# A change to a kernel

A Trainium2 kernel in Tile for eight cores. Each change is traced through the code before it is run; then its result is given, and at the end why.

## The inputs

From the reference program:

~~~python
kernel_name = 'mk_prb_d2_jaxref_r8_179cee'
~~~

The reference program's inputs, by name, type and shape, before any split over the cores:

~~~text
L0_attn_x: bfloat16 [4, 1024, 128]
L0_attn_w_kv_down: bfloat16 [128, 128]
L0_attn_w_kv_up: bfloat16 [128, 2048]
L0_attn_w_q: bfloat16 [128, 1024]
L0_attn_w_out: bfloat16 [1024, 128]
L0_ffn_w_gate: bfloat16 [352, 128]
L0_ffn_w_up: bfloat16 [352, 128]
L0_ffn_w_down: bfloat16 [128, 352]
L1_attn_wq: bfloat16 [128, 128]
L1_attn_bq: bfloat16 [128]
L1_attn_wk: bfloat16 [128, 128]
L1_attn_bk: bfloat16 [128]
L1_attn_wv: bfloat16 [128, 128]
L1_attn_bv: bfloat16 [128]
L1_attn_wo: bfloat16 [128, 128]
L1_attn_bo: bfloat16 [128]
L1_attn_rel_bias: bfloat16 [32, 16]
L1_ffn_W1: bfloat16 [512, 128]
L1_ffn_b1: bfloat16 [512]
L1_ffn_W2: bfloat16 [128, 512]
L1_ffn_b2: bfloat16 [128]
~~~

## The kernel

This version passes the check below. Parts that the changes do not touch are left out, as marked.

~~~python
import numpy as np
from concourse import bass, mybir
from concourse.libnrt import (
    PhysicalAddress,
    get_dma_mask_from_physical,
    logical_to_physical_core_id,
    TRN2_NUM_CORES_PER_NODE as NODE,
)
AF = mybir.ActivationFunctionType
ALU = mybir.AluOpType
AX = mybir.AxisListType
F32, F16, BF, U32, I32 = (mybir.dt.float32, mybir.dt.float16, mybir.dt.bfloat16, mybir.dt.uint32, mybir.dt.int32)
GROUPS = [list(range(8))]
NEG = -1.0e30
S8 = float(np.sqrt(8.0))
# ... lines 16 to 38 left out
def _n_engines(arm, src, dst):
    return bin(get_dma_mask_from_physical(_phys(arm, src), _phys(arm, dst))).count("1")
def _buckets():
    r = np.arange(-127, 257)
    n = r
    nf = np.maximum(n, 1).astype(np.float32)
    large = 16 + (np.log(nf / np.float32(16)) / np.float32(np.log(8.0)) * np.float32(16)).astype(np.int32)
    large = np.minimum(large, 31)
    return np.maximum(np.where(n < 16, n, large), 0)
def kernel(tc, ins, outs):
    nc = tc.nc
    out = outs[0]
    mm = nc.tensor.matmul
    V, A, G = nc.vector, nc.scalar, nc.gpsimd
    import ml_dtypes
    eye = np.eye(128)
    kk, qq = np.meshgrid(np.arange(128), np.arange(128), indexing="ij")
    mT = np.where(kk > qq, NEG, 0.0)
    c_f32 = nc.inline_tensor(eye.astype(np.float32), name="c_eye32")
    c_f16 = nc.inline_tensor(eye.astype(np.float16), name="c_eye16")
    c_flip = nc.inline_tensor(eye[::-1].astype(np.float16), name="c_flip")
    c_bf = nc.inline_tensor(np.concatenate([eye, mT, mT.T], 1).astype(ml_dtypes.bfloat16), name="c_bf")
    sel = np.zeros((128, 8, 128))
    for p in range(2):
        for h in range(8):
            sel[64 * p + h, h, :] = 1.0
    c_sel = nc.inline_tensor(sel.astype(np.float16), name="c_sel")
    bk = _buckets()
# ... lines 67 to 78 stand in the diff
    kR[0] = 1.0
    for r in range(3):
        qR[:, 1 + r, : 128 * (r + 1)] = 1.0
# ... lines 82 to 91 stand in the diff
    from contextlib import ExitStack
    with ExitStack() as es:
        cp = es.enter_context(tc.sbuf_pool(name="cp", bufs=1))
        wk2 = es.enter_context(tc.sbuf_pool(name="wk2", bufs=2))
        dr = es.enter_context(tc.tile_pool(name="dr", bufs=1, space=bass.MemoryType.DRAM))
        def T(shape, dt, name, tag=None):
            return cp.tile(shape, dt, name=name, tag=tag or name)
        pid_s = nc.sync.partition_id()
        h_s = pid_s % 2
        pid_v = nc.vector.partition_id()
        h_v = pid_v % 2
        xb = T([128, 8, 128], BF, "xb")
        xsrc = ins["L0_attn_x"][:, :, :].rearrange("b (t p) c -> p (b t) c", p=128)
        nc.sync.dma_start(out=xb[:, 0:4, :], in_=xsrc[:, 0:4, :])
# ... lines 106 to 108 left out
        wkvd = T([128, 128], BF, "wkvd")
        nc.scalar.dma_start(out=wkvd[:], in_=ins["L0_attn_w_kv_down"][:, :])
        wq0 = T([128, 512], BF, "wq0")
        nc.scalar.dma_start(out=wq0[:], in_=ins["L0_attn_w_q"][:, :])
        wkv = T([128, 2, 512], BF, "wkv")
# ... lines 114 to 116 left out
        cbf = T([128, 3, 128], BF, "cbf")
# ... lines 118 to 121 left out
        id32 = T([128, 128], F32, "id32")
        nc.sync.dma_start(out=id32[:], in_=c_f32[:, :])
        wgu = T([88, 4, 128], BF, "wgu")
        nc.sync.dma_start(out=wgu[:, 0:2, :], in_=ins["L0_ffn_w_gate"][:, :].rearrange("(a p) c -> p a c", p=88))
        nc.sync.dma_start(out=wgu[:, 2:4, :], in_=ins["L0_ffn_w_up"][:, :].rearrange("(a p) c -> p a c", p=88))
        wdn = T([128, 176], BF, "wdn")
        nc.sync.dma_start(out=wdn[:], in_=ins["L0_ffn_w_down"][:, :])
        wo0 = T([128, 4, 128], BF, "wo0")
        nc.sync.dma_start(out=wo0[:], in_=ins["L0_attn_w_out"][:, :].rearrange("(c p) n -> p c n", p=128))
        wl1raw = {}
        for nm in ("wq", "wk", "wv", "wo"):
            wl1raw[nm] = T([128, 128], BF, "l1" + nm)
            nc.sync.dma_start(out=wl1raw[nm][:], in_=ins["L1_attn_" + nm][:, :])
        rb = T([32, 16], BF, "rb")
        nc.sync.dma_start(out=rb[:], in_=ins["L1_attn_rel_bias"][:, :])
        coh = T([32, 384], BF, "coh")
        nc.sync.dma_start(out=coh[:], in_=c_oh[:, :])
        flip = T([128, 128], F16, "flip")
# ... lines 140 to 151 stand in the diff
        nc.sync.dma_start(out=bqk[:, 0, :], in_=ins["L1_attn_bq"][:].unsqueeze(0))
        nc.sync.dma_start(out=bqk[:, 1, :], in_=ins["L1_attn_bk"][:].unsqueeze(0))
        wt1 = T([128, 4, 128], BF, "w1w")
        nc.sync.dma_start(out=wt1[:], in_=ins["L1_ffn_W1"][:, :].rearrange("(c p) n -> p c n", p=128))
        wt2 = T([128, 4, 128], BF, "w2w")
        nc.sync.dma_start(out=wt2[:], in_=ins["L1_ffn_W2"][:, :].rearrange("p (c n) -> p c n", c=4))
        b1 = T([128, 4], BF, "b1")
        bvc = T([128, 1], BF, "bvc")
        bob2 = T([1, 2, 128], BF, "bob2")
        with nc.allow_non_contiguous_dma(reason="bias columns"):
            nc.sync.dma_start(out=b1[:], in_=ins["L1_ffn_b1"][:].rearrange("(c p) -> p c", p=128))
            nc.sync.dma_start(out=bvc[:], in_=ins["L1_attn_bv"][:].unsqueeze(1))
        nc.sync.dma_start(out=bob2[:, 0, :], in_=ins["L1_attn_bo"][:].unsqueeze(0))
        nc.sync.dma_start(out=bob2[:, 1, :], in_=ins["L1_ffn_b2"][:].unsqueeze(0))
        rx = T([128, 8, 128], F16, "rx")
        gat = T([128, 8, 4, 128], BF, "gat")
        V.memset(gat[:], 0.0)
        ones32 = T([128, 128], F32, "ones32")
        G.memset(ones32[:], 1.0)
        mneg = [T([128, 128], F16, f"mneg{i}") for i in range(2)]
        for i in range(2):
            G.memset(mneg[i][:], 0.0)
        v0 = T([128, 8, 8, 65], F16, "v0")
        G.memset(v0[:, :, :, 64:65], 1.0)
        v1 = T([128, 8, 16, 32], F16, "v1")
        V.memset(v1[:], 0.0)
        G.memset(v1[:, :, :, 8:9], 1.0)
        mpad = [T([128, 2, 2, 4, 32], F16, f"mpad{i}") for i in range(2)]
        for i in range(2):
            G.memset(mpad[i][:], 0.0)
        def ln_stats(src, n, nm):
            st = T([128, n, 6], F32, nm + "st")
            mv = T([128, n, 2], F32, nm + "mv")
            for t in range(n):
                V.bn_stats(out=st[:, t, :], in_=src(t))
                V.bn_aggr(out=mv[:, t, :], in_=st[:, t, :])
            v = T([128, n], F32, nm + "v")
            V.tensor_scalar(out=v[:], in0=mv[:, :, 1], scalar1=1e-5, scalar2=None, op0=ALU.add)
            yi = T([128, n], I32, nm + "yi")
            V.tensor_scalar(out=yi[:], in0=v[:].bitcast(I32), scalar1=1, scalar2=None, op0=ALU.arith_shift_right)
            V.tensor_scalar(out=yi[:], in0=yi[:], scalar1=-1.0, scalar2=float(0x5F3759DF), op0=ALU.mult, op1=ALU.add)
            cur = yi[:].bitcast(F32)
            a = T([128, n], F32, nm + "a")
            for it in range(2):
                r = T([128, n], F32, f"{nm}r{it}")
                V.scalar_tensor_tensor(out=a[:], in0=cur, scalar=-0.5, in1=cur, op0=ALU.mult, op1=ALU.mult)
                V.tensor_tensor(out=a[:], in0=a[:], in1=v[:], op=ALU.mult)
                V.scalar_tensor_tensor(out=r[:], in0=a[:], scalar=1.5, in1=cur, op0=ALU.add, op1=ALU.mult)
                cur = r[:]
            return mv, r
        def quant(x3, P, nb, out3, nm):
# ... lines 203 to 205 left out
            def scale():
                am = T([P, nb], F32, nm + "am")
                V.tensor_reduce(out=am[:], in_=x3, axis=AX.X, op=ALU.max, apply_absolute_value=True)
                V.tensor_scalar(out=sc[:], in0=am[:], scalar1=float(np.float32(1.0 / 6.0)), scalar2=1e-12, op0=ALU.mult, op1=ALU.max)
                rc = T([P, nb], F32, nm + "rc")
                V.tensor_scalar(out=rc[:], in0=sc[:], scalar1=1.0 + 2.0**-22, scalar2=None, op0=ALU.mult)
                V.reciprocal(rc[:], rc[:])
                G.tensor_tensor(out=y[:], in0=x3, in1=bc(rc[:]), op=ALU.mult)
            def round_():
                K = wk2.tile([P, nb, 16], F32, tag="qK", name=nm + "K")
                V.tensor_scalar(out=K[:].bitcast(U32), in0=y[:].bitcast(U32), scalar1=EXPMASK, scalar2=None, op0=ALU.bitwise_and)
                V.tensor_scalar(out=K[:], in0=K[:], scalar1=1.0, scalar2=1.5 * 2.0**22, op0=ALU.max, op1=ALU.mult)
                V.tensor_tensor(out=y[:], in0=y[:], in1=K[:], op=ALU.add)
                G.tensor_tensor(out=y[:], in0=y[:], in1=K[:], op=ALU.subtract)
                G.tensor_tensor(out=out3, in0=y[:], in1=bc(sc[:]), op=ALU.mult)
            return scale, round_
        blk = lambda i: slice(128 * i, 128 * i + 128)
        def warm(o):
            n = o.shape[-1]
            mm(o, wq0[:, 0:128], wq0[:, 0:n], start=True, stop=True)
        with tc.collective(replica_groups=GROUPS, shared_outs=[rx[:], gat[:]], sems=5) as cc:
# ... lines 227 to 247 left out
            def norm0(n):
                mv, r = stats[n]
                for t in range(4):
                    V.tensor_scalar(out=xn16[:, 4 * n + t, :], in0=xb[:, 4 * n + t, :], scalar1=mv[:, t, 0:1], scalar2=r[:, t : t + 1], op0=ALU.subtract, op1=ALU.mult)
                for t in range(4):
                    G.tensor_scalar(out=xn[:, 4 * n + t, :], in0=xb[:, 4 * n + t, :], scalar1=mv[:, t, 0:1], scalar2=r[:, t : t + 1], op0=ALU.subtract, op1=ALU.mult)
            half = lambda n: slice(512 * n, 512 * n + 512)
            def front_t(n):
                pt = small("pxT", F16)
                for t in range(4):
                    nc.tensor.transpose(pt[:, blk(t)], xn16[:, 4 * n + t, :], id16[:])
                A.copy(out=xnT[:, half(n)], in_=pt[:, 0:512])
            def front_l(n):
                p = small("plat", tag="po")
                mm(p[:], wkvd[:], xnT[:, half(n)], start=True, stop=True)
                V.tensor_copy(latT[:, half(n)], p[:])
            def front_q(n, c):
                p = big("pq")
                for d in range(2):
                    mm(p[:, half(d)], wq0[:, blk(c + d)], xnT[:, half(n)], start=True, stop=True)
                A.mul(qT[:, c : c + 2, half(n)], p[:].rearrange("p (c n) -> p c n", c=2), 0.125)
            def front_k(n, c, eng):
                p = big("pk")
                for d in range(2):
                    mm(p[:, half(d)], wkv[:, 0, blk(c + d)], latT[:, half(n)], start=True, stop=True)
                (V.tensor_copy if eng is V else A.copy)(out=kT[:, c : c + 2, half(n)], in_=p[:].rearrange("p (c n) -> p c n", c=2))
            def front_v(t, eng):
                p = big("pv")
                for d in range(2):
                    mm(p[:, half(d)], latT[:, blk(t + d)], wkv[:, 1, :], start=True, stop=True)
                (V.tensor_copy if eng is V else A.copy)(out=v0[:, t : t + 2, :, 0:64], in_=p[:].rearrange("p (t h d) -> p t h d", t=2, h=8))
            def rows(par):
                return slice(64 * par, 64 * par + 64)
            def normalise(j, po, par, hs):
                V.reciprocal(rcs[:, j, 4 * par : 4 * par + 4], po[:, :, 64])
                V.tensor_tensor(out=o16s[j][:].rearrange("p a b d -> p (a b) d")[:, hs, :], in0=po[:, :, 0:64], in1=rcs[:, j, 4 * par : 4 * par + 4].unsqueeze(2).to_broadcast([128, 4, 64]), op=ALU.mult)
# ... lines 284 to 295 left out
            def true_max(j):
                mp = wk2.tile([128, 8, 8], F32, tag="mp", name="mp")
                for b in range(j + 1):
                    for par in range(2):
                        bl = true_banks(j, par)[b]
                        tl = big("s")
                        if b == 0:
                            mm(tl[:, 0:512], idbf, mskN.unsqueeze(1).to_broadcast([128, 4, 128]), start=True, stop=False)
                        for n, (h, i) in enumerate(bl):
                            mm(tl[:, blk(n)], qT[rows(par), h // 2, blk(j)], kT[rows(par), h // 2, blk(i)], start=(b > 0 and n == 0), stop=(n == 3))
                        t3 = tl[:, 0:512].rearrange("p (n k) -> p n k", n=4)
                        if b == 0:
                            V.tensor_reduce(out=mp[:, par::2, j], in_=t3, axis=AX.X, op=ALU.max)
                        else:
                            for n, (h, i) in enumerate(bl):
                                V.tensor_reduce(out=mp[:, h, i : i + 1], in_=tl[:, blk(n)], axis=AX.X, op=ALU.max)
# ... lines 312 to 315 left out
            def true_exp(j, mt):
                o16s[j] = wk2.tile([128, 2, 4, 64], F16, tag="o16", name="o16")
                for par in range(2):
# ... lines 319 to 321 left out
                    for b in range(j + 1):
                        bl = true_banks(j, par)[b]
                        tl = big("st")
                        if b == 0:
                            mm(tl[:, 0:512], idbf, mskT.unsqueeze(1).to_broadcast([128, 4, 128]), start=True, stop=False)
                        for n, (h, i) in enumerate(bl):
                            mm(tl[:, blk(n)], kT[rows(par), h // 2, blk(i)], qT[rows(par), h // 2, blk(j)], start=(b > 0 and n == 0), stop=False)
                        for n, (h, i) in enumerate(bl):
                            mm(tl[:, blk(n)], csel[rows(par), h, :], mt[rows(par), :], start=False, stop=(n == 3))
                        pu = wk2.tile([128, 512], BF, tag="put", bufs=8, name="put")
                        A.activation(pu[:], tl[:, 0:512], AF.Exp)
                        for n in range(4):
                            pus[bl[n]] = pu[:, blk(n)]
                    for c in range(4):
                        h = 2 * c + par
                        for i in range(j + 1):
                            mm(po3[:, c, :], pus[(h, i)], v0[:, i, h, :], start=(i == 0), stop=(i == j))
                    normalise(j, po3, par, slice(par, 8, 2))
                transpose_o(j)
            def transpose_o(j):
                p = small("poT", F16)
                for c in range(4):
                    nc.tensor.transpose(p[:, blk(c)], o16s[j][:, c // 2, 2 * (c % 2) : 2 * (c % 2) + 2, :].rearrange("p a b -> p (a b)") , id16[:])
# ... lines 345 to 347 left out
            def unit(j, c):
                w = 128 * (j + 1)
                tl = [big("st") for _ in range(2)]
                warm(tl[0][:, 0:512])
                for i in range(j + 1):
                    for par in range(2):
                        mm(tl[par][:, blk(i)], kT[rows(par), c, blk(i)], qT[rows(par), c, blk(j)], start=(i % 4 == 0), stop=(i % 4 == 3 or i == j))
                pu = pp0.tile([128, 2, w], BF, tag="pu", name="pu")
                for par in range(2):
                    h = 2 * c + par
                    A.activation(pu[:, par, :], tl[par][:, 0:w], AF.Exp, bias=nb[:, h : h + 1])
                G.affine_select(out=pu[:, :, 128 * j : w], in_=pu[:, :, 128 * j : w], pattern=[[0, 2], [1, 128]], compare_op=ALU.is_ge, fill=0.0, base=0, channel_multiplier=-1)
                pend.append((j, c, pu))
            def drain(n=0):
                while len(pend) > n:
                    j, c, pu = pend.pop(0)
# ... lines 364 to 368 left out
                    for par in range(2):
                        h = 2 * c + par
                        for i in range(j + 1):
                            mm(po3[:, 2 * (c % 2) + par, :], pu[:, par, blk(i)], v0[:, i, h, :], start=(i == 0), stop=(i == j))
                    if c % 2:
                        a = c // 2
                        normalise(j, po3, a, slice(4 * a, 4 * a + 4))
                    if c == 3:
                        late.append(j)
            late = []
            def attend(*todo):
                for j, c, *work in todo:
# ... lines 381 to 384 left out
                    if late and late[0] < j and c:
                        transpose_o(late.pop(0))
            def finish0(j):
                pf = small("pf")
                for c in range(4):
                    mm(pf[:, 0:128], oT[:, j, blk(c)], wo0[:, c, :], start=(c == 0), stop=False)
                for a in range(2):
                    mm(pf[:, 0:128], hqT[:, a, blk(j)], wdT[:, a, :], start=False, stop=(a == 1))
                V.tensor_copy(tx[:, j, :], pf[:, 0:128])
                G.tensor_tensor(out=xs[:, j, :], in0=xb[:, j, :], in1=tx[:, j, :], op=ALU.add)
# ... lines 395 to 405 left out
            def ffn_wdt():
                p = small("pwd", F16)
                for a in range(2):
                    nc.tensor.transpose(p[0:88, blk(a)], wdq[:, 88 * a : 88 * a + 88], id16[:])
# ... lines 410 to 416 left out
            def ffn_xt(n):
                xqT = fx["xqT", n] = wk2.tile([128, 512], F32, tag="xqT", bufs=1, name="xqT")
                p = small("pxq")
                for t in range(4):
                    nc.tensor.transpose(p[:, blk(t)], fx["xq", n][:, t, :], id32[:])
                V.tensor_copy(xqT[:], p[:])
                fx["hid", n] = wk2.tile([128, 4, 176], F32, tag="hid", bufs=1, name="hid")
            def ffn_gu(n, t):
# ... lines 425 to 427 left out
                for d in range(2):
                    mm(p3[:, d, 0:352], xqT[:, blk(t + d)], wguT[:], start=True, stop=True)
                th = wk2.tile([128, 2, 176], F32, tag="th", name="th")
                A.activation(th[:], p3[:, :, 0:176], AF.Tanh, scale=0.5)
                sg = wk2.tile([128, 2, 176], F32, tag="sg", name="sg")
                V.scalar_tensor_tensor(out=sg[:], in0=th[:], scalar=1.0, in1=p3[:, :, 0:176], op0=ALU.add, op1=ALU.mult)
                V.scalar_tensor_tensor(out=hid[:, t : t + 2, :], in0=sg[:], scalar=0.5, in1=p3[:, :, 176:352], op0=ALU.mult, op1=ALU.mult)
            def ffn_h(n):
                hq = fx["hq", n] = wk2.tile([128, 4, 176], F16, tag="hq", bufs=1, name="hq")
                fx["qh", n] = quant(fx["hid", n][:].rearrange("p a (n s) -> p (a n) s", s=16), 128, 44, hq[:].rearrange("p a (n s) -> p (a n) s", s=16), f"qh{n}")
                fx["qh", n][0]()
            def ffn_ht(n, a):
                p = small("phq", F16)
                for t in range(4):
# ... lines 442 to 448 stand in the diff
            def l1_weight(nm):
                p = small("pw" + nm, BF)
# ... lines 451 to 458 stand in the diff
                    wl1[nm] = T([128, 128], BF, "t" + nm)
                    V.tensor_copy(wl1[nm][:], p[:, 0:128])
            tab = T([128, 16, 2, 128], F16, "tab")
            tabx = T([128, 16, 128], F16, "tabx")
            def l1_tables():
                p = small("pvec")
                mm(p[0:16, 0:384], rb[:], coh[:], start=True, stop=True)
                vec = T([16, 384], F16, "vec")
                V.tensor_copy(vec[:], p[0:16, 0:384])
                vd = dr.tile([16, 384], F16, name="vd")
                nc.sync.dma_start(out=vd[:], in_=vec[:])
                with nc.allow_non_contiguous_dma(reason="Toeplitz"):
                    for b_, x0 in ((0, 0), (1, 128)):
                        src = bass.AP(tensor=vd[:].tensor, offset=vd[:].offset + x0, ap=[[1, 128], [384, 16], [1, 128]])
                        nc.sync.dma_start(out=tab[:, :, b_, :], in_=src)
                    for r in range(4):
                        nc.sync.dma_start(
                            out=kLt[1 + r : 2 + r, :, :, 9 + r : 10 + r].rearrange("r g i o -> r (g i) o"),
# ... lines 477 to 484 stand in the diff
                def codes():
                    s1 = T([128, 1], F32, nm + "s1")
                    V.tensor_reduce(out=s1[:], in_=w[:].rearrange("p a b -> p (a b)"), axis=AX.X, op=ALU.add, apply_absolute_value=True)
                    p = small("pt" + nm)
                    mm(p[:, 0:1], ones32[:], s1[:], start=True, stop=True)
                    th = T([128, 2], F32, nm + "th")
                    V.tensor_scalar(out=th[:, 0:1], in0=p[:, 0:1], scalar1=1.0 / 65536.0, scalar2=1e-8, op0=ALU.mult, op1=ALU.max)
                    V.tensor_scalar(out=th[:, 0:1], in0=th[:, 0:1], scalar1=0.5, scalar2=None, op0=ALU.mult)
                    V.tensor_scalar(out=th[:, 1:2], in0=th[:, 0:1], scalar1=-1.0, scalar2=None, op0=ALU.mult)
                    V.tensor_scalar(out=a[:], in0=w[:], scalar1=th[:, 0:1], scalar2=None, op0=ALU.is_gt)
                    V.scalar_tensor_tensor(out=a[:], in0=w[:], scalar=th[:, 1:2], in1=a[:], op0=ALU.is_lt, op1=ALU.subtract)
                def turn():
                    p = small("pu" + nm, BF)
                    for c in range(4):
                        nc.tensor.transpose(p[:, blk(c)], a[:, c, :], idbf)
                    wts[nm] = T([128, 4, 128], BF, nm + "t")
                    V.tensor_scalar(out=wts[nm][:].rearrange("p a b -> p (a b)"), in0=p[:, 0:512], scalar1=-1.0, scalar2=None, op0=ALU.mult)
# ... lines 502 to 504 left out
            def l1_consts():
                b1f = wts["b1f"] = T([128, 4], F32, "b1f")
                G.tensor_copy(b1f[:], b1[:])
                p = small("pcr")
                mm(p[0:1, 0:128], bvc[:], wl1["wo"][:], start=True, stop=True)
                crow = wts["crow"] = T([1, 128], F32, "crow")
                V.tensor_tensor(out=crow[:], in0=p[0:1, 0:128], in1=bob2[:, 0, :], op=ALU.add)
                V.tensor_tensor(out=crow[:], in0=crow[:], in1=bob2[:, 1, :], op=ALU.add)
            nb = T([128, 8], F32, "nb")
            run = lambda f, *a: (lambda: f(*a))
            with order():
# ... lines 516 to 524 left out
                front_k(0, 2, A)
                mg0 = true_max(0)
                front_v(0, A)
# ... lines 528 to 534 left out
                V.tensor_scalar(out=dg[:], in0=id32[0:8, 0:8], scalar1=cmin[:, 0:1], scalar2=None, op0=ALU.mult)
                front_t(1)
                p = small("pcb")
                mm(p[:, 0:8], ones32[0:8, :], dg[:], start=True, stop=True)
                V.tensor_scalar(out=nb[:], in0=p[:, 0:8], scalar1=SHIFT, scalar2=None, op0=ALU.add)
                front_v(2, V)
                true_exp(0, mt0)
                attend(
# ... lines 543 to 553 left out
                    (3, 3, run(front_v, 6, A)),
# ... lines 555 to 566 left out
                    (7, 0, lambda: fx["qh", 1][1](), run(l1_weight, "wo"), tern1[0]),
# ... lines 568 to 576 left out
            w1t, w2t, b1f, crow = wts["w1"], wts["w2"], wts["b1f"], wts["crow"]
# ... lines 578 to 582 left out
            V.scalar_tensor_tensor(out=bad[:], in0=ext[:, 1:2], scalar=RC_LO, in1=bad[:], op0=ALU.is_lt, op1=ALU.add)
            p = small("pbad")
            mm(p[0:1, 0:1], bad[:], ones32[:, 0:1], start=True, stop=True)
# ... lines 586 to 598 left out
            def big1(name="d", dt=F32):
                return ps1.tile([128, 1024 if dt == F32 else 2048], dt, tag="d", bufs=3, name=name)
            def misc(name, dt=F32):
                return ps1.tile([128, 512 if dt == F32 else 1024], dt, tag="m", bufs=1, name=name)
            x1 = T([128, 8, 128], F32, "x1", "x32")
            xm16 = T([128, 8, 128], F16, "xm16", "x16")
            xmT = T([128, 1024], F16, "xmT", "xT")
            q1 = T([128, 2, 4, 512], F16, "q1", "qT")
            k1 = T([128, 4, 1024], F16, "k1", "kT")
            g1 = T([128, 4, 512], BF, "g1")
            qaug = {}
            def ln1():
                mv, r = ln_stats(lambda t: x1[:, t, :], 8, "ln1")
                nmr = T([128, 8], F32, "nmr")
                V.scalar_tensor_tensor(out=nmr[:], in0=mv[:, :, 0], scalar=-1.0, in1=r[:], op0=ALU.mult, op1=ALU.mult)
                for t in range(4):
                    V.tensor_scalar(out=xm16[:, t, :], in0=x1[:, t, :], scalar1=mv[:, t, 0:1], scalar2=r[:, t : t + 1], op0=ALU.subtract, op1=ALU.mult)
                    A.activation(xm16[:, 4 + t, :], x1[:, 4 + t, :], AF.Identity, scale=r[:, 4 + t : 5 + t], bias=nmr[:, 4 + t : 5 + t])
                for n in range(2):
                    pt = (misc if n else big1)("pxmT", F16)
# ... lines 619 to 642 stand in the diff
                    mm(p[:, 512 * d : 512 * d + 512], w1t[:, c + d, :], xmT[:, 0:512], start=True, stop=True)
                for d in range(2):
                    A.activation(g1[:, c + d, :], p[:, 512 * d : 512 * d + 512], AF.Gelu, bias=b1f[:, c + d : c + d + 1])
            def values1():
                p = big1("pv1")
                for t in range(8):
                    mm(p[:, blk(t)], xmT[:, blk(t)], wl1["wv"][:], start=(t % 4 == 0), stop=(t % 4 == 3))
                A.copy(out=v1[:, :, :, 0:8], in_=p[:].rearrange("p (t h d) -> p t h d", t=8, h=16))
            def rw(i):
                return slice(32 * i, 32 * i + 32)
            def rw2(u):
                return slice(64 * u, 64 * u + 64)
            def sub(t, h):
                return tab[:, h, 1, :] if t else tabx[:, h, :]
            steps = [(tp, g) for tp in range(2) for g in range(4)]
            dlist = [(s_, tt, v, n) for s_ in range(8) for v in range(2) for tt in range(2) for n in range(2)]
            alist = [(s_, kk, v) for s_ in range(8) for v in range(2) for kk in range(4)]
            mps, pts, po1, o16s1 = {}, {}, {}, {}
            def maxes(d):
                s_, tt, v, n = d
                tp, g = steps[s_]
                t = 2 * tp + tt
                if (tt, v, n) == (0, 0, 0):
                    mps[s_] = wk2.tile([128, 2, 4, 2], F32, tag="mp1", name="mp1")
                tl = big1()
                bd = {t: "d", (t - 1) % 8: "s"}
                hit = [k for k in bd if k // 4 == n]
                def scores():
# ... lines 671 to 681 stand in the diff
                V.tensor_reduce(out=mpad[s_ % 2][:, v, :, v::2, 8], in_=mps[s_][:, :, v::2, :], axis=AX.X, op=ALU.max, negate=True)
            def augment(s_, v):
                tp, g = steps[s_]
                p = misc("pma")
                mm(p[:, 0:256], id16[:], q1[:, v, g, 256 * tp : 256 * tp + 256], start=True, stop=False)
                for tt in range(2):
                    mm(p[:, blk(tt)], mpad[s_ % 2][:, v, tt].rearrange("p a b -> p (a b)"), id16[:], start=False, stop=(tt == 1))
                qa = qaug[s_, v] = wk2.tile([128, 256], F16, tag="qa", bufs=4, name="qa")
                A.copy(out=qa[:], in_=p[:, 0:256])
            def exps(a):
                s_, kk, v = a
                tp, g = steps[s_]
                t0 = 2 * tp
# ... lines 695 to 733 stand in the diff
                o = po1[s_ // 2][:, 256 * (s_ % 2) : 256 * (s_ % 2) + 256]
                oTs[s_] = wk2.tile([128, 256], BF, tag="oTs", name="oTs")
                A.copy(out=oTs[s_][:], in_=o)
            def out_b(s_):
                tp, g = steps[s_]
                if g == 0:
                    o16s1[tp] = wk2.tile([128, 2, 16, 8], F16, tag="o161", name="o161")
# ... lines 741 to 768 stand in the diff
                    cc.remote_dma(gat[:, rank, 2 * tp : 2 * tp + 2, :], y[:].rearrange("p (a b) -> p a b", a=2), remote_sem=cc.sems[1 + tp], **_route(arm, 0))
                    if rank == 0:
                        cc.wait_inc(cc.sems[1 + tp], sum(_n_engines(arm, r, 0) for r in range(8)), acquire=[gat[:]])
                for tt in range(2):
                    (nc.sync, nc.scalar)[tt].dma_start(
                        out=out[:, :, :].rearrange("b (h t p) c -> p (b h) t c", h=2, p=128)[:, :, 2 * tp + tt, :],
                        in_=gat[:, :, 2 * tp + tt, :],
                    )
            LEAD = 7
            with order():
                w = big1("warm")
                for n in range(26):
                    warm(w[:, 0:512])
# ... lines 782 to 806 stand in the diff
                        work.append(exps(alist[n]))
                    if d < len(dlist):
                        work.append(maxes(dlist[d]))
                    for sc, _ in work:
                        sc()
                    for _, bn in work:
# ... lines 813 to 834 stand in the diff
~~~

## The check

Each version is built for the chip and then run in the instruction-level simulator with its race detector on. The run must end, and the outputs must be finite and agree with the reference within bounds. A version can fail by a data race, a semaphore race, a deadlock, NaN or inf, wrong values, a read of memory that it has not written, or a refusal by the build. The simulator fills memory that was never written with NaN and refuses most reads of bytes that still belong to an earlier tile. Tile gives a tile its slot at its first write; tiles of one tag take their slots in the order in which the code first writes them, while other ready work may be reordered; a deadlock over slots is found when the kernel is built.

## Change 1, to the kernel above

~~~diff
--- before.py
+++ after.py
@@ -67,12 +67,11 @@
     oh = (np.arange(32)[:, None] == bk[None, :]).astype(np.float32)
     oh[31, :] -= 1.0
     c_oh = nc.inline_tensor(oh.astype(ml_dtypes.bfloat16), name="c_oh")
-    qL = np.zeros((5, 2, 4, 4, 32))
+    qL = np.zeros((5, 4, 4, 32))
     kL = np.zeros((5, 4, 4, 32))
     kL[0, :, :, 8] = 1.0
     for r in range(4):
-        for v in range(2):
-            qL[1 + r, v, :, v::2, 9 + r] = S8
+        qL[1 + r, :, :, 9 + r] = S8
     qR = np.zeros((2, 5, 512))
     kR = np.zeros((5, 1024))
     qR[:, 0] = 1.0
@@ -82,10 +81,14 @@
         kR[1 + r, 128 * (r + 1) : 128 * (r + 2)] = 1.0
     qR[0, 4] = 1.0
     kR[4, 512:] = 1.0
-    c_qL = nc.inline_tensor(qL.reshape(5, 1024).astype(np.float16), name="c_qL")
+    c_qL = nc.inline_tensor(qL.reshape(5, 512).astype(np.float16), name="c_qL")
     c_kL = nc.inline_tensor(kL.reshape(5, 512).astype(np.float16), name="c_kL")
     c_qR = nc.inline_tensor(qR.reshape(10, 512).astype(np.float16), name="c_qR")
     c_kR = nc.inline_tensor(kR.astype(np.float16), name="c_kR")
+    vm = np.zeros((128, 2), np.float32)
+    for v in range(2):
+        vm[(np.arange(128) // 32) % 2 == v, v] = 1.0 / S8
+    c_vm = nc.inline_tensor(vm, name="c_vm")
     hf = np.zeros((2, 128, 1), np.float32)
     hf[1] = 1.0
     c_hf = nc.inline_tensor(hf.reshape(256, 1), name="c_hf")
@@ -140,12 +143,14 @@
         nc.sync.dma_start(out=flip[:], in_=c_flip[:, :])
         hfl = T([128, 1], F32, "hfl")
         nc.sync.dma_start(out=hfl[:], in_=c_hf[bass.ds(h_s * 128, 128), :])
-        qLt = T([5, 2, 4, 4, 32], F16, "qLt")
+        qLt = T([5, 4, 4, 32], F16, "qLt")
+        vmask = T([128, 2], F32, "vmask")
+        nc.sync.dma_start(out=vmask[:], in_=c_vm[:, :])
         kLt = T([5, 4, 4, 32], F16, "kLt")
         qRt = T([5, 512], F16, "qRt")
         kRt = T([5, 1024], F16, "kRt")
         bqk = T([1, 2, 128], BF, "bqk")
-        nc.sync.dma_start(out=qLt[:].rearrange("r v a b c -> r (v a b c)"), in_=c_qL[:, :])
+        nc.sync.dma_start(out=qLt[:].rearrange("r a b c -> r (a b c)"), in_=c_qL[:, :])
         nc.sync.dma_start(out=kLt[:].rearrange("r a b c -> r (a b c)"), in_=c_kL[:, :])
         nc.sync.dma_start(out=qRt[:], in_=c_qR[bass.ds(h_s * 5, 5), :])
         nc.sync.dma_start(out=kRt[:], in_=c_kR[:, :])
@@ -442,7 +447,7 @@
                     nc.tensor.transpose(p[0:88, blk(t)], fx["hq", n][:, t, 88 * a : 88 * a + 88], id16[:])
                 V.tensor_copy(hqT[:, a, 512 * n : 512 * n + 512], p[0:88, 0:512])
             wl1 = {}
-            twq = T([128, 2, 4, 4, 32], BF, "twq")
+            twq = T([128, 4, 4, 32], BF, "twq")
             twk = T([128, 4, 4, 32], BF, "twk")
             G.memset(twq[:], 0.0)
             G.memset(twk[:], 0.0)
@@ -451,8 +456,7 @@
                 nc.tensor.transpose(p[:, 0:128], wl1raw[nm][:], idbf)
                 p4 = p[:, 0:128].rearrange("p (g i d) -> p g i d", g=4, i=4)
                 if nm == "wq":
-                    for v in range(2):
-                        V.tensor_copy(twq[:, v, :, v::2, 0:8], p4[:, :, v::2, :])
+                    V.tensor_copy(twq[:, :, :, 0:8], p4)
                 elif nm == "wk":
                     V.tensor_copy(twk[:, :, :, 0:8], p4)
                 else:
@@ -477,8 +481,7 @@
                             in_=vd[:, 0:1].unsqueeze(0),
                         )
                 G.tensor_scalar(out=tabx[:], in0=tab[:, :, 1, :], scalar1=hfl[:, 0:1], scalar2=1.0, op0=ALU.mult, op1=ALU.mult)
-                for v in range(2):
-                    G.tensor_copy(qLt[0:1, v, :, v::2, 0:8], bqk[:, 0, :].rearrange("r (g i d) -> r g i d", g=4, i=4)[:, :, v::2, :])
+                G.tensor_copy(qLt[0:1, :, :, 0:8], bqk[:, 0, :].rearrange("r (g i d) -> r g i d", g=4, i=4))
                 G.tensor_copy(kLt[0:1, :, :, 0:8], bqk[:, 1, :].rearrange("r (g i d) -> r g i d", g=4, i=4))
             def ternary(w, nm):
                 a = T([128, 4, 128], BF, nm + "a")
@@ -619,24 +622,18 @@
                     for t in range(4):
                         nc.tensor.transpose(pt[:, blk(t)], xm16[:, 4 * n + t, :], id16[:])
                     (A.copy if n else V.tensor_copy)(out=xmT[:, 512 * n : 512 * n + 512], in_=pt[:, 0:512])
-            def proj_q(g):
-                p = big1("pq1")
+            def proj_q(g, where=None):
+                p = where or misc("pq1")
+                mm(p[:, 0:512], twq[:, g].rearrange("p a b -> p (a b)"), xmT[:, 0:512], start=True, stop=False)
+                mm(p[:, 0:512], qLt[:, g].rearrange("p a b -> p (a b)"), qRt[:], start=False, stop=True)
                 for v in range(2):
-                    o = p[:, 512 * v : 512 * v + 512]
-                    mm(o, twq[:, v, g].rearrange("p a b -> p (a b)"), xmT[:, 0:512], start=True, stop=False)
-                    mm(o, qLt[:, v, g].rearrange("p a b -> p (a b)"), qRt[:], start=False, stop=True)
-                A.mul(q1[:, :, g, :], p[:].rearrange("p (v n) -> p v n", v=2), 1.0 / S8)
-            def proj_k(g):
-                p = big1("pk1")
-                for n in range(2):
-                    s = slice(512 * n, 512 * n + 512)
-                    mm(p[:, s], twk[:, g].rearrange("p a b -> p (a b)"), xmT[:, s], start=True, stop=False)
-                    mm(p[:, s], kLt[:, g].rearrange("p a b -> p (a b)"), kRt[:, s], start=False, stop=True)
-                if g == 0:
-                    A.copy(out=k1[:, g, 0:512], in_=p[:, 0:512])
-                    V.tensor_copy(k1[:, g, 512:1024], p[:, 512:1024])
-                else:
-                    A.copy(out=k1[:, g, :], in_=p[:])
+                    A.activation(q1[:, v, g, :], p[:, 0:512], AF.Copy, scale=vmask[:, v : v + 1])
+            def proj_k(g, n, where=None, eng=A):
+                p = where or misc("pk1")
+                s = slice(512 * n, 512 * n + 512)
+                mm(p[:, 0:512], twk[:, g].rearrange("p a b -> p (a b)"), xmT[:, s], start=True, stop=False)
+                mm(p[:, 0:512], kLt[:, g].rearrange("p a b -> p (a b)"), kRt[:, s], start=False, stop=True)
+                (A.copy if eng is A else V.tensor_copy)(out=k1[:, g, s], in_=p[:, 0:512])
             def ffn1(c):
                 p = big1("ph1")
                 for d in range(2):
@@ -671,11 +668,13 @@
                     for u in range(2):
                         mm(tl[:, 512 * u : 512 * u + 512], q1[rw2(u), v, g, blk(t)], k1[rw2(u), g, 512 * n : 512 * n + 512], start=True, stop=(not hit))
                 def band():
-                    for u in range(2):
-                        h = 4 * g + 2 * u + v
-                        for m, k in enumerate(hit):
-                            tb = tab[:, h, 0, :] if bd[k] == "d" else sub(t, h)
-                            mm(tl[:, 512 * u + 128 * (k % 4) : 512 * u + 128 * (k % 4) + 128], tb, flip[:], start=False, stop=(m == len(hit) - 1))
+                    for m, k in enumerate(hit):
+                        for x in range(2):
+                            for u in range(2):
+                                h = 4 * g + 2 * u + v
+                                tb = tab[:, h, 0, :] if bd[k] == "d" else sub(t, h)
+                                r = rw2(x ^ u)
+                                mm(tl[:, 512 * u + 128 * (k % 4) : 512 * u + 128 * (k % 4) + 128], tb[r], flip[r, :], start=False, stop=(x == 1 and m == len(hit) - 1))
                     V.tensor_reduce(out=mps[s_][:, tt, v::2, n], in_=tl[:].rearrange("p (u k) -> p u k", u=2), axis=AX.X, op=ALU.max)
                 return scores, band
             def augment_max(s_, v):
@@ -695,39 +694,39 @@
                 qa = qaug[s_, v]
                 tl = big1()
                 todo = []
-                for u in range(2):
-                    h = 4 * g + 2 * u + v
-                    for e in range(2):
-                        k = 2 * kk + e
-                        o = tl[:, 512 * u + 256 * e : 512 * u + 256 * e + 256]
-                        if k == t0:
-                            todo.append((u, o, flip[:], tab[:, h].rearrange("p a b -> p (a b)")))
-                        elif k == t0 + 1:
-                            todo.append((u, o[:, 128:256], flip[:], tab[:, h, 0, :]))
-                        elif k == (t0 - 1) % 8:
-                            todo.append((u, o[:, 0:128], flip[:], sub(t0, h)))
+                for e in range(2):
+                    k = 2 * kk + e
+                    if k == t0:
+                        todo.append((256 * e, 256 * e + 256, flip[:], lambda h: tab[:, h].rearrange("p a b -> p (a b)")))
+                    elif k == t0 + 1:
+                        todo.append((256 * e + 128, 256 * e + 256, flip[:], lambda h: tab[:, h, 0, :]))
+                    elif k == (t0 - 1) % 8:
+                        todo.append((256 * e, 256 * e + 128, flip[:], lambda h: sub(t0, h)))
                 def scores():
                     for e in range(2):
                         k = 2 * kk + e
                         for u in range(2):
                             mm(tl[:, 512 * u + 256 * e : 512 * u + 256 * e + 256], k1[rw2(u), g, blk(k)], qa[rw2(u), :], start=(e == 0), stop=(e == 1 and not todo))
                 def band():
-                    for n, (u, o, l, r_) in enumerate(todo):
-                        mm(o, l, r_, start=False, stop=all(x[0] != u for x in todo[n + 1 :]))
+                    for n, (a0, a1, l, r_) in enumerate(todo):
+                        for x in range(2):
+                            for u in range(2):
+                                r = rw2(x ^ u)
+                                mm(tl[:, 512 * u + a0 : 512 * u + a1], l[r], r_(4 * g + 2 * u + v)[r], start=False, stop=(x == 1 and n == len(todo) - 1))
                     pu = pp1.tile([128, 1024], BF, tag="pu1", name="pu1")
                     A.activation(pu[:], tl[:], AF.Exp)
                     for u in range(2):
                         for e in range(2):
                             pts[s_, 2 * u + v, 2 * kk + e] = pu[:, 512 * u + 256 * e : 512 * u + 256 * e + 256]
                 return scores, band
-            def values(s_, kk):
+            def values(s_, kk, heads=range(4)):
                 g = steps[s_][1]
-                if s_ % 2 == 0 and kk == 0:
+                if s_ % 2 == 0 and kk == 0 and s_ // 2 not in po1:
                     po1[s_ // 2] = ps1.tile([128, 512], F32, tag="o", bufs=1, name="po1")
                 o = po1[s_ // 2][:, 256 * (s_ % 2) : 256 * (s_ % 2) + 256]
                 for e in range(2):
                     k = 2 * kk + e
-                    for i in range(4):
+                    for i in heads:
                         mm(o[rw(i), :], v1[:, k, 4 * g + i, :], pts.pop((s_, i, k)), start=(k == 0), stop=(k == 7), tile_position=(0, 32 * i))
             oTs = {}
             def out_a(s_):
@@ -741,28 +740,38 @@
                 p = misc("poT1", BF)
                 for tt in range(2):
                     nc.tensor.transpose(p[:, blk(tt)], oTs[s_][:, blk(tt)], idbf)
+                yield
                 p4 = p[:, 0:256].rearrange("p (t i d) -> p t i d", t=2, i=4)
                 rc = wk2.tile([128, 2, 4], F32, tag="rc1", name="rc1")
                 V.reciprocal(rc[:], p4[:, :, :, 8])
                 V.tensor_tensor(out=o16s1[tp][:, :, 4 * g : 4 * g + 4, :], in0=p4[:, :, :, 0:8], in1=rc[:].unsqueeze(3).to_broadcast([128, 2, 4, 8]), op=ALU.mult)
-            def fin1(tp):
+                yield
+            ys = {}
+            def fin1(tp, deep=False):
                 o16 = o16s1.pop(tp)
+                pf = big1("pf1") if deep else None
+                if deep:
+                    fin_ffn(tp, pf)
                 p = misc("poT2", F16)
                 for tt in range(2):
                     nc.tensor.transpose(p[:, blk(tt)], o16[:, tt].rearrange("p a b -> p (a b)"), id16[:])
                 oT1 = wk2.tile([128, 256], F16, tag="oT1", name="oT1")
                 A.copy(out=oT1[:], in_=p[:, 0:256])
-                pf = misc("pf1")
+                yield
+                if not deep:
+                    pf = misc("pf1")
+                    fin_ffn(tp, pf)
                 for tt in range(2):
-                    t = 2 * tp + tt
-                    o = pf[:, blk(tt)]
+                    mm(pf[:, blk(tt)], oT1[:, blk(tt)], wl1["wo"][:], start=False, stop=True)
+                yield
+                ys[tp] = T([128, 256], BF, f"y{tp}")
+                V.tensor_tensor(out=ys[tp][:], in0=pf[:, 0:256], in1=x1[:, 2 * tp : 2 * tp + 2, :].rearrange("p a b -> p (a b)"), op=ALU.add)
+                yield
+            def fin_ffn(tp, pf):
+                for tt in range(2):
                     for c in range(4):
-                        mm(o, g1[:, c, blk(t)], w2t[:, c, :], start=(c == 0), stop=False)
-                    mm(o, ones32[0:1, :], crow[:], start=False, stop=False)
-                    mm(o, oT1[:, blk(tt)], wl1["wo"][:], start=False, stop=True)
-                y = T([128, 256], BF, f"y{tp}")
-                V.tensor_tensor(out=y[:], in0=pf[:, 0:256], in1=x1[:, 2 * tp : 2 * tp + 2, :].rearrange("p a b -> p (a b)"), op=ALU.add)
-                return y
+                        mm(pf[:, blk(tt)], g1[:, c, blk(2 * tp + tt)], w2t[:, c, :], start=(tt + c == 0), stop=False)
+                    mm(pf[:, blk(tt)], ones32[0:1, :], crow[:], start=False, stop=False)
             def send(tp, y):
                 for arm in tc.SwitchCoreId([mybir.EngineType.Pool], n=4 * NODE):
                     rank = arm.logical % 8
@@ -782,25 +791,51 @@
                 V.tensor_tensor(out=x1[:, 0:4, :], in0=xs[:, bass.ds(h_v * 4, 4), :], in1=rx[:, bass.ds(h_v * 4, 4), :], op=ALU.add)
                 V.tensor_tensor(out=x1[:, 4:8, :], in0=xs[:, bass.ds(4 - h_v * 4, 4), :], in1=rx[:, bass.ds(4 - h_v * 4, 4), :], op=ALU.add)
                 ln1()
-                proj_q(0)
-                proj_k(0)
+                p = big1("pqk")
+                proj_q(0, p[:, 0:512])
+                proj_k(0, 0, p[:, 512:1024], V)
+                proj_k(0, 1, eng=V)
                 def after_max(d):
                     if d % 4 == 3:
                         augment_max(d // 8, (d // 4) % 2)
-                def lead(d):
+                def both_k(g):
+                    p = big1("pk1")
+                    for n in range(2):
+                        proj_k(g, n, p[:, half(n)])
+                fill = {0: [lambda: ffn1(0)], 1: [lambda: ffn1(2)], 3: [lambda: proj_q(1, big1("pq1"))], 5: [lambda: both_k(1)]}
+                for d in range(LEAD):
                     sc, bn = maxes(dlist[d])
                     sc()
                     bn()
                     after_max(d)
-                    if d >= 2 and (d - 2) % 4 == 3:
-                        augment((d - 2) // 8, ((d - 2) // 4) % 2)
-                fill = [lambda: ffn1(0), lambda: ffn1(2), values1, lambda: proj_q(1), lambda: proj_k(1), lambda: proj_q(2), lambda: proj_k(2), lambda: proj_q(3), lambda: proj_k(3)]
-                for d in range(LEAD):
-                    lead(d)
-                    if fill:
-                        fill.pop(0)()
-                ys = {}
-                for n in range(len(alist) + 8):
+                    if d == 5:
+                        augment(0, 0)
+                    for f in fill.get(d, ()):
+                        f()
+                slots = {n: [] for n in range(72)}
+                put = lambda n, f, *a: slots[n].append(lambda: f(*a))
+                put(0, values1)
+                for g, n0 in ((2, 1), (3, 9)):
+                    put(n0, proj_k, g, 0)
+                    put(n0 + 2, proj_k, g, 1)
+                    put(n0 + 4, proj_q, g)
+                for h in range(1, 16):
+                    put(4 * h + 5 - LEAD, augment, h // 2, h % 2)
+                for s_ in range(7):
+                    for kk in range(4):
+                        put(8 * s_ + 6 + 2 * kk, values, s_, kk)
+                    put(8 * s_ + 12, out_a, s_)
+                    ob = out_b(s_)
+                    put(8 * s_ + 16, next, ob)
+                    put(8 * s_ + 17, next, ob)
+                fin = []
+                put(43, lambda: fin.append(fin1(0)))
+                for n in (43, 44, 45):
+                    put(n, lambda: next(fin[0]))
+                for kk in range(4):
+                    put(58 + kk, values, 7, kk, (0, 2))
+                    put(62 + kk - (kk == 3), values, 7, kk, (1, 3))
+                for n in range(len(slots)):
                     work = []
                     d = n + LEAD
                     if n < len(alist):
@@ -813,22 +848,12 @@
                         bn()
                     if d < len(dlist):
                         after_max(d)
-                    m = d - 2
-                    if m % 4 == 3 and m < len(dlist):
-                        augment(m // 8, (m // 4) % 2)
-                    if n == 1:
-                        for f in fill:
-                            f()
-                    for s_ in range(8):
-                        last = s_ == 7
-                        for kk in range(4):
-                            if n == 8 * s_ + (6 + kk if last else 7 + 2 * kk):
-                                values(s_, kk)
-                        if n == 8 * s_ + (9 if last else 13):
-                            out_a(s_)
-                        if n == 8 * s_ + (9 if last else 15):
-                            out_b(s_)
-                            if steps[s_][1] == 3:
-                                ys[steps[s_][0]] = fin1(steps[s_][0])
+                    for f in slots[n]:
+                        f()
+                out_a(7)
+                for _ in out_b(7):
+                    pass
+                for _ in fin1(1, True):
+                    pass
             for tp in range(2):
                 send(tp, ys[tp])
~~~

### Trace

1. The diff in order.
 - `qL`/`qLt` lose the `v` axis: `[5,4,4,32]`, `c_qL` 5x512.
 - New `c_vm`/`vmask` `[128,2]` F32, 1/S8 where (p//32)%2 == v, loaded on SP.
 - `twq` becomes `[128,4,4,32]`, filled by one copy. The bias copy into `qLt[0:1]` loses its loop.
 - `proj_q`/`proj_k` use one 512-column bank, in tag "m" or a given slice. ScalarE writes `q1` twice with scale `vmask`.
 - The band matmuls in `maxes` and `exps` split K=128 into two 64-row halves, `rw2(x ^ u)`.
 - `values` takes `heads`.
 - `out_b` and `fin1` become generators; `fin_ffn` is split out.
 - A slot table of 72 entries replaces the conditional schedule.

2. Query projection. Old: for v, columns i with i%2 == v were nonzero and both were scaled by 1/S8. New: all i are projected once, and `vmask[:, v]` keeps the partitions whose 32-block has parity v. Partition 32i+9+r had S8 in `qL` and becomes 1.0 after scaling, as before. `vmask` is written by its DMA before ScalarE reads it, an edge Tile tracks. The page on ScalarE allows a per-partition pointer scale. Masked lanes give 0 times a finite number. This closes equal.

3. Slices for `proj_q(0, p[:, 0:512])` and `proj_k(0, 0, p[:, 512:1024], V)`: two banks of one "d" tile, each with its own start and stop. `proj_k(0, 1, eng=V)` takes a "m" tile. `both_k(1)` uses `half(0)` and `half(1)`. Each output is at most 512 fp32, one bank. Closed.

4. Are q and k ready when read? LEAD is 7, so d = n+7. Step 1 begins at d=8, n=1; `proj_q(1)` and `both_k(1)` run after d=3 and d=5. Step 2 begins at d=16, n=9; its three pieces sit in slots 1, 3, 5. Step 3 begins at d=24, n=17; slots 9, 11, 13. `augment` number h sits at 4h-2, after maxes 4h+3 in slot 4h-4, before exps 4h. h=0 runs at d=5. Closed.

5. The split band. Can two row tiles write one bank at once? Order for one m: (bank 0, rows 0-63), (bank 1, rows 64-127), (bank 0, rows 64-127), (bank 1, rows 0-63). The third reuses the row tile that the second occupies, and the second was issued after the first with equal length. The Trainium skill says MATMULs start and complete in program order, and that concurrent writes by different row tiles into one bank × quadrant collide. The ordering makes overlap unlikely, but nothing explicit forbids it; a small risk stays. The sum of the two halves equals the full K=128 product, and `stop` falls on x == 1 of the last entry.

6. Tag "m", one slot, with generators that hold it over slots. `out_b(s_)` opens at 8s+16 and is read at 8s+17. Augment falls at 4h-2, so 2, 6, 10 and so on, never between. `fin1(0)` runs at 43, 44, 45: poT2 is read at 43, pf1 is opened and used at 44, read at 45; augments are at 42 and 46, `out_b(4)` at 48. No tile is reopened while an unread one is held. `o16s1[0]` is made at 16 and last written at 41 (`out_b(3)`). Closed.

7. `values` for s_ 0 to 5: slots 8s+6, 8, 10, 12. For s_=0, kk=0 at slot 6 needs exps indices 0 and 4; both are done. kk=3 at 12 needs 3 and 7. `out_a` follows at 12, appended after `values`. Step 1 starts at 14, after step 0's last trip at 12, so the two halves of one bank do not have open groups together. `po1[1]` opens at 22, after `out_a(1)` at 20.

8. The tail. s_=6 gives values at 54, 56, 58, 60. s_=7 has `put(58 + kk, values, 7, kk, (0, 2))`, so 58, 59, 60, 61, then heads 1 and 3 at 62, 63, 64, 64. Inputs exist: v=0 exps are indices 56 to 59 and v=1 are 60 to 63. But 6 // 2 == 7 // 2 == 3: both steps use `po1[3]`, a `[128, 512]` F32 tile, exactly one 2 KiB bank; step 6 has columns 0:256 and step 7 has 256:512. Do their groups overlap?

9. Run by hand on TensorE.
 - Slot 54 and 56: step 6, k=0..3, all heads, start at k=0.
 - Slot 58: `values(6, 2)`, k=4 and 5 accumulate. Then `values(7, 0, (0, 2))`, k=0, with `start=(k == 0)` true for i=0 and i=2: partitions 0-31 and 64-95, columns 256:512.
 - Slot 60: `values(6, 3)`, k=6 and 7, start false, columns 0:256.
 By the Trainium skill on PSUM, a start matmul clears the written bits of the whole 2 KiB bank over the quadrants it writes, columns 0:256 included; the data remains. So at slot 60, k=6 finds the bits clear in quadrants 0 and 2 and overwrites. k=7 then adds. Heads 0 and 2 of step 6 lose k=0 to 5, three quarters of the keys. The old slots for step 6 were 55, 57, 59, 61 and for step 7 62 to 65, with no overlap.

10. Does anything hide it? Heads 1 and 3 of step 7 start at 62, after step 6 ended at 60, so they are harmless. `out_a(6)` copies columns 0:256 at slot 60 after the overwrite. Column 8 of each head, the denominator, is overwritten alike, so the quotient is a finite softmax over key blocks 6 and 7 only. Heads 8 and 10 (g=2) for tp=1 are thus wrong on every core, and reach `ys[1]` through `wo`. No semaphore or wait is missed: the issue order is legal and on the chip the error is silent.

11. `fin1(1, True)`: start only at tt+c == 0; tt=1's first matmul finds clear bits and overwrites, then adds. `poT2` in "m" comes after `out_b(7)` has read poT1.

12. Weighing. The bank clearing in step 9 is certain on every schedule that keeps TensorE order, and on the chip it yields finite errors. The row-tile sharing of step 5 is only a possibility. What remains open is whether two heads averaged over a quarter of the keys exceed the bounds; that is likely. The forecast is wrong values.

Verdict before the run: it gives wrong values (chance of passing: 8 in 100).

### Result

The version failed with a data race.

~~~text
concourse.bass_interp.WorkerRaceCondition: Worker process crashed during simulation: 5 (exit code 1), 6 (exit code 1)
Worker 5 raised bass_rust.PsumBankConflict: PSUM bank conflict (core 4): PE WRITE(d_4113) and the earlier PE WRITE(d_4113) both use PSUM bank 0, partitions 0-31, and nothing orders them: the earlier instruction is PE instruction #1652 and engine PE is only synchronized with PE instructions through #1642. PSUM collision: two Tensor Engine matmuls from different row tiles (stationary operands at SBUF partitions 0 and 64, tiling mode 64x128) write the same PSUM bank quadrant (partitions 0-127 and 0-127) without ordering. The PE array runs different row tiles of one tiling mode concurrently; on tr [cut]
Prior Instruction I-4116 :  PE Matmult out=[dt.float32@d_4113_set:[[1024, 128], [1, 128]]] in=[dt.float16@flip_143_set:[[128, 64], [1, 128]], dt.float16@tab_221_set:[[4096, 64], [1, 128]]] start_tensor_calc=False stop_tensor_calc=False tile_size=(64, 128) tile_position=(0, 0) ldweights=False  layer=timed_kernel
Current Instruction I-4118 :  PE Matmult out=[dt.float32@d_4113_set:[[1024, 128], [1, 128]]] in=[dt.float16@flip_143_set+8192:[[128, 64], [1, 128]], dt.float16@tab_221_set+262144:[[4096, 64], [1, 128]]] start_tensor_calc=False stop_tensor_calc=True tile_size=(64, 128) tile_position=(64, 0) ldweights=False  layer=timed_kernel
Prior Instruction Traceback:
File "kernel.py", line 809, in kernel
bn()
File "kernel.py", line 677, in band
mm(tl[:, 512 * u + 128 * (k % 4) : 512 * u + 128 * (k % 4) + 128], tb[r], flip[r, :], start=False, stop=(x == 1 and m == len(hit) - 1))
~~~

## Why change 1 failed

Another version passed the same check. Against the failing version (the hunks that bear on the fault; one other is left out):

~~~diff
--- before.py
+++ after.py
@@ -56,7 +56,8 @@
     mT = np.where(kk > qq, NEG, 0.0)
     c_f32 = nc.inline_tensor(eye.astype(np.float32), name="c_eye32")
     c_f16 = nc.inline_tensor(eye.astype(np.float16), name="c_eye16")
-    c_flip = nc.inline_tensor(eye[::-1].astype(np.float16), name="c_flip")
+    fl = eye[::-1]
+    c_flip = nc.inline_tensor(np.concatenate([fl, np.roll(fl, 64, 0)], 1).astype(np.float16), name="c_flip")
     c_bf = nc.inline_tensor(np.concatenate([eye, mT, mT.T], 1).astype(ml_dtypes.bfloat16), name="c_bf")
     sel = np.zeros((128, 8, 128))
     for p in range(2):
@@ -139,8 +140,8 @@
         nc.sync.dma_start(out=rb[:], in_=ins["L1_attn_rel_bias"][:, :])
         coh = T([32, 384], BF, "coh")
         nc.sync.dma_start(out=coh[:], in_=c_oh[:, :])
-        flip = T([128, 128], F16, "flip")
-        nc.sync.dma_start(out=flip[:], in_=c_flip[:, :])
+        flip = T([128, 2, 128], F16, "flip")
+        nc.sync.dma_start(out=flip[:].rearrange("p a b -> p (a b)"), in_=c_flip[:, :])
         hfl = T([128, 1], F32, "hfl")
         nc.sync.dma_start(out=hfl[:], in_=c_hf[bass.ds(h_s * 128, 128), :])
         qLt = T([5, 4, 4, 32], F16, "qLt")
@@ -462,8 +463,8 @@
                 else:
                     wl1[nm] = T([128, 128], BF, "t" + nm)
                     V.tensor_copy(wl1[nm][:], p[:, 0:128])
-            tab = T([128, 16, 2, 128], F16, "tab")
-            tabx = T([128, 16, 128], F16, "tabx")
+            tab = T([128, 2, 16, 2, 128], F16, "tab")
+            tabx = T([128, 2, 16, 128], F16, "tabx")
             def l1_tables():
                 p = small("pvec")
                 mm(p[0:16, 0:384], rb[:], coh[:], start=True, stop=True)
@@ -474,13 +475,16 @@
                 with nc.allow_non_contiguous_dma(reason="Toeplitz"):
                     for b_, x0 in ((0, 0), (1, 128)):
                         src = bass.AP(tensor=vd[:].tensor, offset=vd[:].offset + x0, ap=[[1, 128], [384, 16], [1, 128]])
-                        nc.sync.dma_start(out=tab[:, :, b_, :], in_=src)
+                        nc.sync.dma_start(out=tab[:, 0, :, b_, :], in_=src)
+                    for a in range(2):
+                        nc.sync.dma_start(out=tab[64 * a : 64 * a + 64, 1], in_=tab[64 - 64 * a : 128 - 64 * a, 0])
                     for r in range(4):
                         nc.sync.dma_start(
                             out=kLt[1 + r : 2 + r, :, :, 9 + r : 10 + r].rearrange("r g i o -> r (g i) o"),
                             in_=vd[:, 0:1].unsqueeze(0),
                         )
-                G.tensor_scalar(out=tabx[:], in0=tab[:, :, 1, :], scalar1=hfl[:, 0:1], scalar2=1.0, op0=ALU.mult, op1=ALU.mult)
+                for a in range(2):
+                    G.tensor_scalar(out=tabx[:, a], in0=tab[:, a, :, 1, :], scalar1=hfl[:, 0:1], scalar2=1.0, op0=ALU.mult, op1=ALU.mult)
                 G.tensor_copy(qLt[0:1, :, :, 0:8], bqk[:, 0, :].rearrange("r (g i d) -> r g i d", g=4, i=4))
                 G.tensor_copy(kLt[0:1, :, :, 0:8], bqk[:, 1, :].rearrange("r (g i d) -> r g i d", g=4, i=4))
             def ternary(w, nm):
@@ -649,8 +653,8 @@
                 return slice(32 * i, 32 * i + 32)
             def rw2(u):
                 return slice(64 * u, 64 * u + 64)
-            def sub(t, h):
-                return tab[:, h, 1, :] if t else tabx[:, h, :]
+            def sub(t, r, x, h):
+                return tab[r, x, h, 1, :] if t else tabx[r, x, h, :]
             steps = [(tp, g) for tp in range(2) for g in range(4)]
             dlist = [(s_, tt, v, n) for s_ in range(8) for v in range(2) for tt in range(2) for n in range(2)]
             alist = [(s_, kk, v) for s_ in range(8) for v in range(2) for kk in range(4)]
@@ -672,9 +676,11 @@
                         for x in range(2):
                             for u in range(2):
                                 h = 4 * g + 2 * u + v
-                                tb = tab[:, h, 0, :] if bd[k] == "d" else sub(t, h)
-                                r = rw2(x ^ u)
-                                mm(tl[:, 512 * u + 128 * (k % 4) : 512 * u + 128 * (k % 4) + 128], tb[r], flip[r, :], start=False, stop=(x == 1 and m == len(hit) - 1))
+                                r = rw2(u)
+                                tb = tab[r, x, h, 0, :] if bd[k] == "d" else sub(t, r, x, h)
+                                c = 64 * (x == u)
+                                o = 512 * u + 128 * (k % 4) + c
+                                mm(tl[:, o : o + 64], tb, flip[r, x, c : c + 64], start=False, stop=(x == 1 and m == len(hit) - 1))
                     V.tensor_reduce(out=mps[s_][:, tt, v::2, n], in_=tl[:].rearrange("p (u k) -> p u k", u=2), axis=AX.X, op=ALU.max)
                 return scores, band
             def augment_max(s_, v):
@@ -697,22 +703,22 @@
                 for e in range(2):
                     k = 2 * kk + e
                     if k == t0:
-                        todo.append((256 * e, 256 * e + 256, flip[:], lambda h: tab[:, h].rearrange("p a b -> p (a b)")))
+                        todo.append((256 * e, 256 * e + 256, lambda r, x, h: tab[r, x, h].rearrange("p a b -> p (a b)")))
                     elif k == t0 + 1:
-                        todo.append((256 * e + 128, 256 * e + 256, flip[:], lambda h: tab[:, h, 0, :]))
+                        todo.append((256 * e + 128, 256 * e + 256, lambda r, x, h: tab[r, x, h, 0, :]))
                     elif k == (t0 - 1) % 8:
-                        todo.append((256 * e, 256 * e + 128, flip[:], lambda h: sub(t0, h)))
+                        todo.append((256 * e, 256 * e + 128, lambda r, x, h: sub(t0, r, x, h)))
                 def scores():
                     for e in range(2):
                         k = 2 * kk + e
                         for u in range(2):
                             mm(tl[:, 512 * u + 256 * e : 512 * u + 256 * e + 256], k1[rw2(u), g, blk(k)], qa[rw2(u), :], start=(e == 0), stop=(e == 1 and not todo))
                 def band():
-                    for n, (a0, a1, l, r_) in enumerate(todo):
+                    for n, (a0, a1, f) in enumerate(todo):
                         for x in range(2):
                             for u in range(2):
-                                r = rw2(x ^ u)
-                                mm(tl[:, 512 * u + a0 : 512 * u + a1], l[r], r_(4 * g + 2 * u + v)[r], start=False, stop=(x == 1 and n == len(todo) - 1))
+                                r = rw2(u)
+                                mm(tl[:, 512 * u + a0 : 512 * u + a1], flip[r, x, :], f(r, x, 4 * g + 2 * u + v), start=False, stop=(x == 1 and n == len(todo) - 1))
                     pu = pp1.tile([128, 1024], BF, tag="pu1", name="pu1")
                     A.activation(pu[:], tl[:], AF.Exp)
                     for u in range(2):
@@ -823,18 +829,18 @@
                     put(4 * h + 5 - LEAD, augment, h // 2, h % 2)
                 for s_ in range(7):
                     for kk in range(4):
-                        put(8 * s_ + 6 + 2 * kk, values, s_, kk)
-                    put(8 * s_ + 12, out_a, s_)
+                        put(8 * s_ + 6 + (2 - s_ // 6) * kk, values, s_, kk)
+                    put(8 * s_ + (12 if s_ < 6 else 10), out_a, s_)
                     ob = out_b(s_)
-                    put(8 * s_ + 16, next, ob)
-                    put(8 * s_ + 17, next, ob)
+                    put(8 * s_ + (16 if s_ < 6 else 11), next, ob)
+                    put(8 * s_ + (17 if s_ < 6 else 12), next, ob)
                 fin = []
                 put(43, lambda: fin.append(fin1(0)))
                 for n in (43, 44, 45):
                     put(n, lambda: next(fin[0]))
                 for kk in range(4):
                     put(58 + kk, values, 7, kk, (0, 2))
-                    put(62 + kk - (kk == 3), values, 7, kk, (1, 3))
+                    put(62 + kk - kk // 3, values, 7, kk, (1, 3))
                 for n in range(len(slots)):
                     work = []
                     d = n + LEAD
~~~

The rule: two TensorE matmuls from different row tiles of one tiling mode must not write one PSUM bank quadrant unordered. The message states it, and the PSUM skill page gives it as software's duty.

Change 1 split the band matmul into two 64-row halves with `r = rw2(x ^ u)`. For `u=0`, `x=0` uses rows 0-63 and `x=1` uses rows 64-127, while the output stays at `512 * u`, which is bank 0. I-4116 (`tile_position=(0, 0)`) and I-4118 (`tile_position=(64, 0)`) are that pair on `d_4113`. Between them likely comes only the `x=0`, `u=1` matmul, into bank 1. The band in `exps` has the same pattern.

In the passing kernel the band contracted all 128 rows and the row-tiled scores kept `rw2(u)` in bank `u`.

The repair sets `r = rw2(u)`. It stores the other half on the same rows, through `np.roll(fl, 64, 0)` and the half-swapped copy `tab[64 * a : 64 * a + 64, 1]`. Each bank then gets one row tile: a cure, not a silencing.

A chip may be exposed too: the page measured error 1004 for such pairs at 4 or more fp32 columns, and these write 128. With another matmul between the two, as here, it is not run.

The trace in hindsight. Step 5 found the pair and let it go. It wrote "The ordering makes overlap unlikely, but nothing explicit forbids it". It took in-order start and completion, plus the row tile shared with the matmul between, as enough to make a clash of the two writes unlikely. The PSUM page it cited says that different row tiles cannot access one bank at the same time and that software must synchronise them. `r = rw2(x ^ u)` beside `512 * u` has no such order, on every trip with a hit. Step 12 then ranked this certain finding below a later one, as "only a possibility".

Steps 8 and 9 hold on recount. `values(7, 0, (0, 2))` at slot 58 clears bits in the bank of step 6, whose k=6 and 7 come at slot 60. This second fault was not run, since the race came first. The passing version lacks it: `(2 - s_ // 6) * kk` puts step 6 at slots 54 to 57, and `out_a(6)` precedes `values(7, 0, (0, 2))` in slot 58.

To carry over. When a matmul's contraction is split over partition halves, list the row tile and the PSUM bank of each piece. If one bank quadrant gets pieces from two row tiles of one tiling mode, program order on TensorE does not count as an order between them.
